# A change to a kernel

A Trainium2 kernel in Tile. Each change is traced through the code before it is run; then its result is given, and at the end why.

## The inputs

From the reference program:

~~~python
kernel_name = 'mk_seq_postln_d1_jaxref_r4_43dfb8'
~~~

The reference program's inputs, by name, type and shape:

~~~text
L0_attn_x: float32 [8, 1024, 256]
L0_attn_Wq: float32 [256, 1024]
L0_attn_bq: float32 [1024]
L0_attn_Wk: float32 [256, 1024]
L0_attn_bk: float32 [1024]
L0_attn_Wv: float32 [256, 1024]
L0_attn_bv: float32 [1024]
L0_attn_Wo: float32 [1024, 256]
L0_attn_bo: float32 [256]
L0_ffn_in_proj_w: float32 [768, 256]
L0_ffn_in_proj_b: float32 [768]
L0_ffn_out_proj_w: float32 [256, 256]
L0_ffn_out_proj_b: float32 [256]
L0_ffn_ln1_g: float32 [256]
L0_ffn_ln1_b: float32 [256]
L0_ffn_ln2_g: float32 [256]
L0_ffn_ln2_b: float32 [256]
L0_ffn_wg: float32 [256, 8]
L0_ffn_w1: float32 [8, 256, 1024]
L0_ffn_b1: float32 [8, 1024]
L0_ffn_w2: float32 [8, 1024, 256]
L0_ffn_b2: float32 [8, 256]
~~~

## The kernel

This version passes the check below. Parts that the changes do not touch are left out, as marked.

~~~python
from contextlib import ExitStack
import concourse.bass as bass
import concourse.tile as tile
from concourse import mybir
from concourse.masks import make_identity, make_upper_triangular
from concourse._compat import with_exitstack
FP = mybir.dt.float32
BF = mybir.dt.bfloat16
I32 = mybir.dt.int32
ET = mybir.EngineType
AF = mybir.ActivationFunctionType
ALU = mybir.AluOpType
AX = mybir.AxisListType
PSUM = bass.MemoryType.PSUM
P = 128
D = 256
DC = D // P
H1, C1 = 16, 64
HID = H1 * C1
L, N = 8, 1024
NT = L * N // P
NJ = N // P
# ... lines 23 to 25 left out
PB = P // L
HW2 = 64
RW = 2 * D + 1
EARLY = 2
# ... lines 30 to 32 left out
def fused_kernel(ctx: ExitStack, tc: tile.TileContext, a: dict, out: bass.AP):
    nc = tc.nc
    const = ctx.enter_context(tc.tile_pool(name="const", bufs=1))
    small = ctx.enter_context(tc.tile_pool(name="small", bufs=4))
    ident = const.tile([P, P], FP, name="ident")
    make_identity(nc, ident)
# ... lines 39 to 44 left out
    def norm_scalars(r, rs=None):
# ... lines 46 to 51 left out
        if rs is None:
# ... lines 53 to 55 left out
    both = ctx.enter_context(tc.tile_pool(name="both", bufs=1))
    share = {
        "wk": both.tile([P, DC, HID], FP, name="wk"),
        "wq": both.tile([P, DC, HID], FP, name="wq"),
        "wv": both.tile([P, DC, HID], FP, name="wv"),
        "bias": both.tile([P, 2, HID + 4 * E], FP, name="bias"),
        "V": both.tile([P, 2, H1, 4, 32], FP, name="V0"),
        "R": both.tile([P, 4, 8, C1], FP, name="R0"),
        "bqk": both.tile([P, 4], FP, name="bqk"),
        "in_b_v": both.tile([P, D + E], FP, name="row_in_b_v"),
        "wg": both.tile([P, DC, E], FP, name="wg"),
        "ww": both.tile([P, DC, 3, E], FP, name="ww"),
        "wrow": both.tile([P, 2, E], FP, name="wrow"),
        "mean": both.tile([P, E], FP, name="mean"),
        **{n: both.tile([P, DC], FP, name=f"col_{n}") for n in ("ln1_g", "ln1_b", "out_b")},
        "rep": both.tile([P, L, PB], BF, name="rep"),
        "other": both.tile([P, L, PB], BF, name="other"),
    }
    view = {
        "wi": share["wk"][:, :, : 3 * D + E],
        "x": [
            share["wq"].rearrange("p c (l d) -> p (c l) d", d=D),
            share["R"].rearrange("p c h i -> p (c h i)").rearrange("p (l d) -> p l d", d=D),
        ],
        "xT": share["wv"].rearrange("p c (b l n) -> p c b l n", l=L, n=PB),
        "qk": share["V"].rearrange("p j h u c -> p (j h u c)").rearrange("p (c w n) -> p c w n", c=DC, w=2),
# ... lines 82 to 85 left out
    V = matrix(share["V"], "j h u c")
    view["experts"] = [
        [matrix(share["wk"], "c f"), matrix(share["wq"], "c f")],
        [matrix(share["wv"], "c f"), matrix(share["bias"], "k f")[:, :FC, :]],
        [V[:, :FC, :], V[:, FC:, :]],
    ]
    phase_a(tc, a, ident, x1_d, norm_scalars, share, view)
# ... lines 93 to 102 left out
    phase_b(tc, a, ident, x1_d, rows_d, lg_d, keep, norm_scalars, share, view)
    phase_c(tc, a, ident, rows_d, keep, out, view)
# ... lines 105 to 123 left out
    nc.gpsimd.memset(new("quarter", [P, 1]), 0.25 * EPS)
def phase_a(tc, a, ident, x1_d, norm_scalars, share, view):
    nc = tc.nc
    G = 4
    NR = 4
    T0, TC = 352, 320
    own = slice(T0, T0 + TC)
    nb = TC // 32
    levels = {
        "A": [(16, 0, nb // 2)],
        "B": [(16, nb // 2, nb // 2)],
        "C": [(8, 0, 2 * nb)],
        "F": [(4, 0, 4 * nb), (2, 0, 8 * nb), (1, 0, 16 * nb), (0, 0, TC)],
    }
    both_heads = ((0, 0, 64, True), (1, 0, 64, True))
    last_heads = ((2, 0, 64, True), (3, 0, 64, True))
    whole = {0: both_heads, 1: last_heads, 2: tuple((h, 1, 32, True) for h in range(4))}
    plan = {
        0: whole,
        1: {0: both_heads, 2: ((0, 1, 32, True), (2, 0, 32, False), (3, 0, 32, False))},
        2: {
            1: ((2, 0, 32, False), (3, 0, 64, True)),
            2: ((0, 0, 32, False), (1, 0, 32, False), (2, 1, 32, True), (3, 1, 32, True)),
        },
        3: whole,
# ... lines 149 to 151 left out
    slot = {c: s for s, c in enumerate(chunk)}
    with (
        tc.tile_pool(name="aw", bufs=1) as wp,
        tc.tile_pool(name="ax", bufs=2) as xp,
        tc.tile_pool(name="aone", bufs=1) as op,
        tc.tile_pool(name="atok", bufs=2) as tp,
        tc.tile_pool(name="apair", bufs=3, space=PSUM) as pq,
        tc.tile_pool(name="aps", bufs=1, space=PSUM) as pps,
        tc.manual_schedule(),
    ):
# ... lines 162 to 180 left out
        for to, of, n in ((0, 0, 2), (2, 5, 3), (5, 2, 3)):
            nc.scalar.dma_start(bv[:, to : to + n], bv_c[:, of : of + n], allow_slow_non_contiguous=True)
# ... lines 183 to 193 left out
        )
        for u in range(4):
            r = slice(32 * u, 32 * u + 32)
            nc.vector.tensor_copy(sel[r], ident[r, None, r].to_broadcast([32, 4, 32]))
            nc.vector.tensor_copy(late[r], tri[r, r])
        HH = HID // 2
        lim = {}
        for n, big in (("hi", 3e38), ("lo", -3e38)):
            lim[n] = wp.tile([P, HH], BF, name=f"lim_{n}")
# ... lines 203 to 209 stand in the diff
        )
        nc.vector.tensor_scalar(minus, minus, odd, -1.0, ALU.mult, ALU.mult)
        NV = 2 * H1 - TC // C1
        Rs, Ls, Vs = [], [], []
        for i in range(2):
            Ls.append(wp.tile([P, 16, 4, 32], FP, name=f"L{i}"))
            R = wp.tile([P, 4, 8, C1], FP, name=f"R{i}") if i else share["R"]
            nc.gpsimd.memset(R, 0.0)
            Rs.append(R)
            V = wp.tile([P, NV, 4, 32], FP, name=f"V{i}") if i else share["V"].rearrange("p j h u c -> p (j h) u c")[:, :NV]
            nc.gpsimd.memset(V, 0.0)
            for aa in range(4):
                nc.gpsimd.memset(V[32 * aa : 32 * aa + 32, :, :, 8 * aa + 4 : 8 * aa + 5], 1.0)
            Vs.append(V)
        def preset(i):
            nc.vector.tensor_copy(Ls[i], minus[:, None, :, None].to_broadcast([P, 16, 4, 32]))
        preset(0)
        event = wp.tile([1, 1], FP, name="event")
        wait = mybir.DependencyInfo(mybir.DependencyClass.Sync, mybir.DependencyReason.DATA)
        nd = wp.tile([P, 2, HID], FP, name="nd")
        Ss = [wp.tile([P, 4, 2 * G, C1], FP, name=f"S{i}") for i in range(2)]
        nc.gpsimd.memset(Ss[0][:, :, 2 * G - 2 :, 0:32], 0.0)
        nc.gpsimd.memset(Ss[1][:, :, :3, 0:32], 0.0)
        part = {w: wp.tile([P, 2, TC // 2], FP, name=f"part{w}") for w in (16, 8, 4, 2, 1)}
# ... lines 234 to 239 stand in the diff
            k = state["k", t]
            cols = slice(half * 512, half * 512 + 512)
            ps = pps.tile([P, 512], FP, name="ps")
            for c in range(DC):
                nc.tensor.matmul(ps, xT_of[t][:, c, :], w["k"][:, c, cols], start=c == 0, stop=c == DC - 1)
            nc.vector.tensor_tensor(k[:, cols], ps, bias["k"][:, cols], ALU.add)
        def proj_v(t, half):
            if half == 0:
                state["vT", t] = op.tile([P, HID // P, P], FP, name="vT")
            vT = state["vT", t]
            ps = pps.tile([P, 512], FP, name="ps")
            for i in range(4):
                ch = 4 * half + i
# ... lines 253 to 260 left out
            nc.vector.tensor_tensor(
                vT[:, 4 * half : 4 * half + 4, :],
                ps.rearrange("p (i t) -> p i t", i=4),
                bv[:, 4 * half : 4 * half + 4, None].to_broadcast([P, 4, P]),
                ALU.add,
            )
        def spread_v(t, ww, half):
            src = state["vT", t].rearrange("p i (w u a b) -> p i w u a b", w=2, u=4, a=4)
            for qd in (2 * half, 2 * half + 1):
# ... lines 270 to 278 stand in the diff
            cols = slice(half * 512, half * 512 + 512)
            ps = pps.tile([P, 512], FP, name="ps")
            for c in range(DC):
                nc.tensor.matmul(ps, xT_of[t][:, c, :], w["q"][:, c, cols], start=c == 0, stop=c == DC - 1)
            nc.vector.scalar_tensor_tensor(
                qm[:, 0, cols], ps, C1**-0.5, bias["q"][:, cols], ALU.mult, ALU.add
            )
        def extrema(t, half):
            if half == 0:
                state["qm", t] = xp.tile([P, 2, HID], FP, name="qm")
            k = state["k", t]
            cols = slice(half * HH, half * HH + HH)
# ... lines 291 to 324 stand in the diff
        def gather(r):
            one = nc.gpsimd.memset(event, 0.0)
            for _, dma in state["moved"]:
                tc.add_manual_dep(one.ins, dma.ins.name, wait, reason="operands")
            state["ready", r % 2] = one, state["moved"]
        def scores(t, c, which):
            r = c // 2
            R, Lt = Rs[r % 2], Ls[r % 2]
            h0 = (c % 2) * G
            pair = [pq.tile([P, 2, 512], FP, name="pair") for _ in range(2)]
            bank = [pair[u // 2][:, u % 2, :] for u in range(4)]
            work = plan[c % 4][which]
            n = max(w[2] for w in work)
            starts, at = {}, 0
            for h, jb, m, mask in work:
                starts[h] = at
                at += 4 * m
            fill = [starts[w[0]] for w in work if w[3]]
            masked = [w[0] for w in work if w[3]]
            a0, a1 = fill[0], fill[-1] + 4 * n
            for h, jb, m, mask in sorted(work, key=lambda w: w[3]):
                if h == masked[0]:
                    for u in range(4):
                        pr = slice(32 * u, 32 * u + 32)
                        nc.tensor.matmul(
                            bank[u][:, a0:a1].rearrange("p (n i) -> p n i", i=n)[:, :, 0:32],
                            sel[pr].rearrange("p a j -> p (a j)"),
                            late[pr, None, :].to_broadcast([32, (a1 - a0) // n, 32]),
# ... lines 353 to 356 left out
                for u in range(4):
                    pr = slice(32 * u, 32 * u + 32)
                    one = nc.tensor.matmul(
                        bank[u][:, starts[h] : starts[h] + 4 * m].rearrange("p (b i) -> p b i", i=m),
                        Lt[pr, 2 * (h0 + h) + jb].rearrange("p a j -> p (a j)"),
                        R[pr, :, h0 + h, 64 - m :],
# ... lines 363 to 366 left out
                    ready, moved = state["ready", r % 2]
                    tc.add_manual_dep(one.ins, ready.ins.name, wait, reason="operands")
                    for part_, dma in moved:
                        if part_ is None or part_ == u:
                            tc.declare_no_dep(one.ins, dma.ins, reason="waited for by the event")
            es = spare.pop(0)
            for i in range(2):
                nc.scalar.activation(es[i][:, :, :at], pair[i][:, :, :at], AF.Exp)
            state["e", t, c, which] = es, starts
        def sums(t, c, which):
            ww, g = divmod(c, 4)
# ... lines 378 to 383 left out
            for h in heads:
# ... lines 385 to 389 left out
                spans.append((at, width))
                at += 4 * width
                for x, (k, (_, jb, n, _)) in enumerate(todo):
                    e, starts = state["e", t, c, k]
                    for u in range(4):
                        nc.tensor.matmul(
                            dst[32 * u : 32 * u + 32, :, width - n :],
                            Vs[ww][:, H1 * jb + v, u, :],
# ... lines 398 to 402 left out
            last = alone or which == 1 and g not in inner
            if not alone:
                spare.append(state.pop(("e", t, c, which))[0])
            if last:
                spare.append(state.pop(("e", t, c, 2))[0])
# ... lines 408 to 411 left out
            to = G * (g % 2) + heads[0]
            pieces = [(0, 2)] if spans[0][1] == spans[1][1] else [(0, 1), (1, 1)]
            for x, nh in pieces:
                start, width = spans[x]
                nc.scalar.copy(
                    S[:, :, to + x : to + x + nh, C1 - width :].rearrange("p b h i -> p h b i"),
# ... lines 418 to 421 left out
            if last and g % 2 == 1:
                state["back"] = ww, g
                if c != 1:
                    bring_back(t)
        def bring_back(t):
            ww, g = state["back"]
            S, h0 = Ss[g // 2], g * G
            tok = nd[64 * ww : 64 * ww + 64].rearrange("(x b) s f -> x b s f", b=4)
            Sx = S.rearrange("(x b) c h i -> x b c (h i)", b=8)
            cols = slice((h0 - G) * C1, (h0 + G) * C1)
            for b in range(4):
                nc.gpsimd.dma_start(tok[:, b, 0, cols], Sx[:, b, b, :])
            nc.gpsimd.dma_start(nd[64 * ww : 64 * ww + 64, 1, cols], Sx[:, 4])
        def token_v(t, ps):
            for i in range(2):
                nc.tensor.transpose(ps[:, (2 + i) * P : (3 + i) * P], state["vT", t][:, HID // P - 2 + i, :], ident)
            state["vt", t] = op.tile([P, TC], FP, name="vt")
            state["pv", t] = ps
        def token_v_more(t, ps, at):
            for x, (ch, r) in enumerate(((2, slice(96, 128)), (5, slice(0, 32)))):
                nc.tensor.matmul(
                    ps[:, at + 32 * x : at + 32 * x + 32],
                    state["vT", t][:, slot[ch], :],
                    ident[:, r],
# ... lines 446 to 448 left out
        def token_v_more_out(t, ps, at):
            for x in range(2):
                nc.scalar.copy(
                    state["vt", t][:, (TC - 32) * x : (TC - 32) * x + 32], ps[:, at + 32 * x : at + 32 * x + 32]
                )
        def token_v_out(t):
            nc.scalar.copy(state["vt", t][:, 32 : TC - 32], state["pv", t][:, 2 * P :])
        def token_row(row, level, second):
            w, b, nb = level
            if w:
                return row.rearrange("p (b z i) -> p b z i", z=2, i=w)[:, b : b + nb, second, :]
            return row
        def token_tiles(t, n):
            tiles = []
            flat, at = None, 0
            for w, b, nb in levels[n]:
                if w > 1:
                    if flat is None:
                        size = sum(x * x * y for x, _, y in levels[n] if x > 1)
                        flat = (tp if n != "F" else op).tile([P, size], FP, name="s" if n != "F" else "s4")
                    s = flat[:, at : at + nb * w * w].rearrange("p (b i j) -> p b i j", b=nb, i=w)
                    at += nb * w * w
                else:
                    s = part[w][:, 1, :]
                    s = s[:, :, None] if w else s
                tiles.append(s)
            state["s", t, n] = flat, tiles
        def token_scores(t, n):
            token_tiles(t, n)
            for level, s in zip(levels[n], state["s", t, n][1]):
                w = level[0]
                k, q = token_row(state["k", t][:, own], level, 0), token_row(state["qm", t][:, 0, own], level, 1)
# ... lines 481 to 487 stand in the diff
                m = token_row(state["qm", t][:, 1, own], level, 1)
# ... lines 489 to 496 stand in the diff
            for level, s in zip(levels[n], tiles):
# ... lines 498 to 512 stand in the diff
        def token_sums(t, n):
            for level, s in zip(levels[n], state["s", t, n][1]):
# ... lines 515 to 537 stand in the diff
            state["attT", t] = op.tile([P, HID // P, P], FP, name="attT")
            ps = pq.tile([P, 2, 512], FP, name="pair").rearrange("p a (c t) -> p (a c) t", t=P)
            for c in range(HID // P):
                nc.tensor.transpose(ps[:, c, :], state["att", t][:, c * P : (c + 1) * P], ident)
            nc.scalar.copy(state["attT", t], ps)
        def residual(t):
            xr = op.tile([P, D], FP, name="xr")
            nc.sync.dma_start(xr, x_d[:, t, :])
            state["xr", t] = xr
        def residual_bias(t):
# ... lines 548 to 550 left out
            ps = pps.tile([P, 512], FP, name="ps")
# ... lines 552 to 561 left out
        def output(t, half):
            attT, ps = state["attT", t], state["po", t]
            for c in range(4 * half, 4 * half + 4):
# ... lines 565 to 567 left out
            if half == 1:
# ... lines 569 to 571 left out
        def normal(t):
# ... lines 573 to 590 left out
        def lead_mask():
# ... lines 592 to 594 left out
            for h in range(2):
                r = slice(h * HW2, h * HW2 + PB)
                nc.vector.tensor_copy(rep[r], ident[r, None, r].to_broadcast([PB, L, PB]))
# ... lines 598 to 600 left out
        def lead_logits():
            def column(n):
                return share[n][:, :, None].to_broadcast([P, DC, E])
            ww, wg, mean, wrow = (share[n] for n in ("ww", "wg", "mean", "wrow"))
            ones = share["wk"][:, 0, HID - P :]
            nc.vector.memset(ones, 1.0)
            w = ww[:, :, 0, :]
# ... lines 608 to 612 left out
            nc.vector.tensor_tensor(w, w, mean[:, None, :].to_broadcast([P, DC, E]), ALU.subtract)
            nc.vector.tensor_copy(view["wi"][:, :, 3 * D :], w)
            nc.vector.tensor_tensor(ww[:, :, 1, :], w, column("out_b"), ALU.mult)
            nc.vector.tensor_tensor(ww[:, :, 2, :], wg, column("ln1_b"), ALU.mult)
            for c in range(DC):
                nc.tensor.matmul(
                    ps[:, 1, : 2 * E],
                    ones,
                    ww[:, c, 1:, :].rearrange("p k e -> p (k e)"),
# ... lines 622 to 626 left out
        def lead_turn(k):
            ps = pq.tile([P, 2, 512], FP, name="pair")
            for i in range(4):
                for c in range(DC):
                    n = 2 * (i % 2) + c
                    nc.tensor.transpose(
                        ps[:, i // 2, n * P : (n + 1) * P], view["x"][0][:, 4 * k + i, c * P : (c + 1) * P], ident
# ... lines 634 to 639 left out
        def lead_qk(c, which):
# ... lines 641 to 643 left out
            for half in range(2):
                for d in range(DC):
                    nc.tensor.matmul(
                        ps[:, half, :],
                        view["wi"][:, d, ch * P : (ch + 1) * P],
                        xT[:, d, half * 512 : half * 512 + 512],
# ... lines 650 to 659 left out
        def lead_v(k):
# ... lines 661 to 671 left out
            nc.vector.tensor_tensor(
                view["v"][:, 2 * k : 2 * k + 2, :],
                ps[:, :, : D + E],
                share["in_b_v"][:, None, :].to_broadcast([P, 2, D + E]),
# ... lines 676 to 686 left out
                (lead_v, 0),
                (lead_v, 1),
                (lead_qk, 1, 0),
                (lead_qk, 1, 1),
                (lead_v, 2),
                (lead_v, 3),
            ],
        }
        between = {
# ... lines 696 to 727 stand in the diff
                return
            which, fn, *args = job
            tt = t + {"+": 1, "": 0, "-": -1, "--": -2, "all": 0}[which]
            if 0 <= tt < NT or which == "all":
                fn(tt, *args)
        proj_k(0, 0)
        extrema(0, 0)
        proj_q(0, 0)
        products(0, 0)
        maxima(0, 0)
# ... lines 738 to 742 left out
        proj_v(0, 1)
        spread_v(0, 0, 0)
        spread_v(0, 0, 1)
        token_v(0, pps.tile([P, 512], FP, name="ps"))
        token_v_more(0, state["pv", 0], 0)
        token_v_more_out(0, state["pv", 0], 0)
        token_v_out(0)
        preset(1)
        extrema(0, 1)
# ... lines 752 to 757 stand in the diff
            live, more = t < NT, t + 1 < NT
# ... lines 759 to 766 stand in the diff
                    gather((c + 1) // 2 % 4)
                if live and c % 2 == 0 and c < 6:
                    build(t, c // 2 + 1)
                elif c == 6 and more:
                    build(t + 1, 0)
                if before is not None:
                    sums(*before)
                    before = None
                if c == 6 and t + 2 < NT:
# ... lines 776 to 778 left out
                for job in fill_a.get(c, ()):
                    side(t, job)
                for fn, *args in lead.get((t, c), ()):
# ... lines 782 to 784 left out
                for job in middle.get(c, ()):
                    side(t, job)
                side(t, between.get(c))
# ... lines 788 to 794 left out
                for job in fill_b.get(c, ()):
                    side(t, job)
        normal(NT - 1)
# ... lines 798 to 800 left out
def phase_b(tc, a, ident, x1_d, rows_d, lg_d, keep, norm_scalars, share, view):
    nc = tc.nc
    HW = 64
    B = P // L
    NB = P // B
    with (
        tc.tile_pool(name="bw", bufs=1) as wp,
        tc.tile_pool(name="bgroup", bufs=2) as gp,
        tc.tile_pool(name="bx", bufs=1) as xp,
        tc.tile_pool(name="bwork", bufs=2) as kp,
        tc.tile_pool(name="bsc", bufs=2, space=PSUM) as p2,
        tc.tile_pool(name="bps", bufs=1, space=PSUM) as p1,
        tc.tile_pool(name="bfill", bufs=3, space=PSUM) as pf,
        tc.manual_schedule(),
    ):
        wi, bqk, rep, other = view["wi"], share["bqk"], share["rep"], share["other"]
        ww, wrow = share["ww"], share["wrow"]
        rows = {"in_b_v": share["in_b_v"]}
        for n in ("out_b", "ln1_g", "ln1_b", "ln2_b"):
            rows[n] = wp.tile([P, D + E], FP, name=f"row_{n}")
            nc.scalar.dma_start(rows[n][:, :D], a[n].partition_broadcast(P))
# ... lines 822 to 830 left out
        G = {("x", 0): view["x"][0], ("x", 1): view["x"][1], ("qk", 0): view["qk"], ("v", 0): view["v"]}
# ... lines 832 to 835 left out
        def beside():
            ps = pf.tile([P, 512], FP, name="fill")
            for k in range(DC):
                for c in range(DC):
                    nc.tensor.matmul(
                        ps[:, k * E : (k + 1) * E],
                        outw[:, c, k * P : (k + 1) * P],
                        ww[:, c, 0, :],
# ... lines 844 to 850 left out
        def turn_x(j, l0):
# ... lines 852 to 855 left out
            for l in range(2):
                for c in range(DC):
                    n = 2 * l + c
                    nc.tensor.transpose(
                        ps[:, n * P : (n + 1) * P], G["x", j][:, l0 + l, c * P : (c + 1) * P], ident
                    )
            for l, copy in enumerate((nc.vector.tensor_copy, nc.scalar.copy)):
                copy(
                    G["xT", j][:, :, :, l0 + l, :],
                    ps[:, l * D : (l + 1) * D].rearrange("p (c b n) -> p c b n", c=DC, n=B),
                )
        def project_qk(j, c, which, half):
            xT = G["xT", j].rearrange("p c b l n -> p c (b l n)")
            cols = slice(half * 512, half * 512 + 512)
            ch = which * DC + c
            ps = pf.tile([P, 512], FP, name="fill")
            for d in range(DC):
                nc.tensor.matmul(
                    ps, wi[:, d, ch * P : (ch + 1) * P], xT[:, d, cols], start=d == 0, stop=d == DC - 1
                )
            nc.scalar.activation(
                G["qk", j][:, c, which, cols],
# ... lines 878 to 882 left out
        def project_v(j, b):
# ... lines 884 to 891 left out
            nc.vector.tensor_tensor(G["v", j][:, b, :], ps[:, : D + E], rows["in_b_v"], ALU.add)
            if b == NB - 1:
                move_logits(j)
        def move_logits(j):
            for l in range(L):
                nc.sync.dma_start(
                    lg_d[j].rearrange("(b n) l e -> l n b e", n=B)[l],
                    G["v", j][l * B : (l + 1) * B, :, D:],
# ... lines 900 to 902 left out
        def scores(j, c, ib):
# ... lines 904 to 906 left out
            for h in range(2):
                nc.tensor.matmul(
                    sc[:, h, :].rearrange("p (b k) -> p b k", b=4),
                    rep[prs[h]].rearrange("p l n -> p (l n)"),
                    other[prs[h]].rearrange("p l n -> p (l n)")[:, None, :].to_broadcast([HW, 4, P]),
# ... lines 912 to 915 left out
            for b in range(4):
                cols = slice((4 * ib + b) * P, (4 * ib + b + 1) * P)
                for h in range(2):
                    nc.tensor.matmul(
                        sc[:, h, b * P : (b + 1) * P],
                        qk[prs[h], c, 0, cols],
                        qk[prs[h], c, 1, cols],
# ... lines 923 to 927 left out
            nc.vector.tensor_reduce(mx, sc.rearrange("p h (b k) -> p (h b) k", b=4), AX.X, ALU.max)
# ... lines 929 to 932 left out
        def weights(state, half):
            sc, mx, s, sm = state
            for g in range(4 * half, 4 * half + 4):
                nc.scalar.activation(
                    s[:, g, :],
                    sc[:, g // 4, (g % 4) * P : (g % 4 + 1) * P],
                    AF.Exp,
# ... lines 940 to 942 left out
        def normed(state):
            sc, mx, s, sm = state
            nc.vector.reciprocal(sm, sm)
            nc.vector.tensor_tensor(s, s, sm[:, :, None].to_broadcast([P, 8, P]), ALU.mult)
        def turn_s(state):
            pt, s = state[0], state[2]
            for g in range(8):
                nc.tensor.transpose(pt[:, g // 4, (g % 4) * P : (g % 4 + 1) * P], s[:, g, :], ident)
# ... lines 951 to 953 left out
        def weighted(j, c, ib, sT):
# ... lines 955 to 968 left out
            nc.scalar.copy(
                G["oT", j][:, c, :, 64 * ib : 64 * ib + 64].rearrange("p l (b n) -> p b l n", n=B),
                ps.rearrange("p (b l n) -> p b l n", b=4, n=B),
            )
        def residual(j, l0):
            xb = kp.tile([P, 2, D], FP, name="xb")
            nc.gpsimd.tensor_tensor(
                xb, G["x", j][:, l0 : l0 + 2, :], rows["out_b"][:, None, :D].to_broadcast([P, 2, D]), ALU.add
            )
            G["xb", j, l0] = xb
        def output(j, l):
# ... lines 980 to 993 left out
            scalars.append(norm_scalars(r, G["rs", j][:, l : l + 1]))
        def normal(j, l0):
# ... lines 996 to 998 left out
            for l in range(2):
                mean, rs = sc[l]
                nc.vector.scalar_tensor_tensor(
                    y[:, l, :], r[:, l, :], mean, rows["ln1_g"][:, :D], ALU.subtract, ALU.mult
                )
                nc.vector.scalar_tensor_tensor(
                    y[:, l, :], y[:, l, :], rs, rows["ln1_b"][:, :D], ALU.mult, ALU.add
                )
            nc.gpsimd.tensor_tensor(
                yx[:, :, D:],
                G["x", j][:, l0 : l0 + 2, :],
                rows["ln2_b"][:, None, :D].to_broadcast([P, 2, D]),
# ... lines 1011 to 1013 left out
        def over_experts(v):
            return v[:, :, None].to_broadcast([P, L, E])
        def exps(j):
            lg = G["lg", j]
            nc.vector.tensor_tensor(lg, lg, over_experts(G["rs", j]), ALU.mult)
            nc.vector.tensor_tensor(lg, lg, wrow[:, None, 1, :].to_broadcast([P, L, E]), ALU.add)
            top = kp.tile([P, L], FP, name="top")
            nc.vector.tensor_reduce(top, lg, AX.X, ALU.max)
            nc.vector.tensor_tensor(lg, lg, over_experts(top), ALU.subtract)
            nc.scalar.activation(lg, lg, AF.Exp)
        def choice(j):
            lg = G["lg", j]
            total = kp.tile([P, L], FP, name="total")
            nc.vector.tensor_reduce(total, lg, AX.X, ALU.add)
            nc.vector.reciprocal(total, total)
            nc.vector.tensor_tensor(lg, lg, over_experts(total), ALU.mult)
            gate = kp.tile([P, L, 1], FP, name="gate")
            nc.vector.tensor_reduce(gate[:, :, 0], lg, AX.X, ALU.max)
            nc.sync.dma_start(rows_v[j][:, :, 2 * D :], gate, allow_slow_non_contiguous=True)
            rank = keep["rank"][:, None, :].to_broadcast([P, L, E])
            nc.vector.tensor_tensor(lg, lg, over_experts(gate[:, :, 0]), ALU.is_equal)
            nc.vector.tensor_tensor(lg, lg, rank, ALU.mult)
            nc.vector.tensor_reduce(red_v[:, j], lg, AX.X, ALU.max)
            nc.vector.tensor_tensor(hot_v[:, j], rank, over_experts(red_v[:, j]), ALU.is_equal)
        def load_expert(e, piece, w1=True):
            f0 = piece * 2 * P
            G["we", e, piece] = []
            for n in ("w1", "w2") if w1 else ("w2",):
                w = kp.tile([P, 2, D], FP, name=n)
                src = a["w1T" if n == "w1" else n][e, f0 : f0 + 2 * P, :]
                nc.sync.dma_start(w, src.rearrange("(c p) d -> p c d", p=P))
                G["we", e, piece].append(w)
# ... lines 1046 to 1073 left out
        def fills(j):
# ... lines 1075 to 1078 left out
            X = 0 <= j < E - EARLY
            def put(part, ok, fn, *args):
                if ok:
                    o[part].append((fn, *args))
            last = j == NJ
# ... lines 1084 to 1093 left out
            put(0, X, expert_bias, EARLY + j, 0)
            put(0, N, project_qk, nxt, 0, 0, 0)
            put(0, O, normal, prv, 0)
# ... lines 1097 to 1102 left out
            put(1, O, normal, prv, 2)
            put(1, O, output, prv, 4)
            put(1, X, expert_bias, EARLY + j, 1)
# ... lines 1106 to 1110 left out
            put(2, O, normal, prv, 4)
# ... lines 1112 to 1114 left out
            put(2, X, expert_bias, EARLY + j, 2)
# ... lines 1116 to 1118 left out
            put(2, O and not last, normal, prv, 6)
# ... lines 1120 to 1123 left out
            put(3, X, expert_bias, EARLY + j, 3)
            put(3, N, project_qk, nxt, 1, 1, 0)
            put(3, O, choice, prv)
            put(3, last, normal, prv, 6)
# ... lines 1128 to 1134 left out
        before = None
        for j in range(NJ + 1):
            parts = fills(j)
            for n in range(4):
                work = list(parts[n])
                def some(k):
                    for _ in range(k):
                        if work and not (n == 0 and before and work[0][0] is output):
                            fn, *args = work.pop(0)
                            fn(*args)
                live = 0 <= j < NJ
                e = {(NJ - 1, 1): EARLY, (NJ - 1, 2): EARLY + 2, (NJ, 0): EARLY + 1}.get((j, n))
                if e is not None:
                    for w, name in zip(view["experts"][e % 3], ("w1T", "w2")):
# ... lines 1149 to 1174 left out
def phase_c(tc, a, ident, rows_d, keep, out, view):
    nc = tc.nc
    ST = CAP // P
    Q = 4
    NQ = NT // Q
    with (
        tc.tile_pool(name="cone", bufs=1) as op,
        tc.tile_pool(name="cwork", bufs=4) as kp,
        tc.tile_pool(name="crow", bufs=6) as gp,
        tc.tile_pool(name="cnorm", bufs=3) as np_,
        tc.tile_pool(name="cp", bufs=3, space=PSUM) as pp,
        tc.tile_pool(name="cw", bufs=1, space=PSUM) as pw,
        tc.tile_pool(name="cq", bufs=4, space=PSUM) as pq,
        tc.manual_schedule(),
    ):
        hot, red, first, place = keep["hot"], keep["red"], keep["first"], keep["place"]
        flat = hot.rearrange("p e t -> p (e t)")
# ... lines 1192 to 1196 left out
        wait = mybir.DependencyInfo(mybir.DependencyClass.Sync, mybir.DependencyReason.DATA)
        def load(e, halves=(0, 1), behind=None):
            if 0 in halves:
                ex[e] = view["experts"][e % 3]
            for h in halves:
                fs = slice(h * FC // 2, (h + 1) * FC // 2)
                for w, n in zip(ex[e], ("w1T", "w2")):
                    one = nc.sync.dma_start(w[:, fs, :], a[n][e].rearrange("(c p) d -> p c d", p=P)[:, fs, :])
                    if behind is not None:
                        tc.add_manual_dep(one.ins, behind.ins.name, wait, reason="transfers in turn with the rows")
# ... lines 1207 to 1234 left out
        p_in = pp.tile([P, 512], FP, name="ps")
        nc.tensor.matmul(p_in, keep["before"], flat, start=True, stop=True)
        p_tot = pp.tile([P, 512], FP, name="ps")
        nc.tensor.matmul(p_tot, keep["ones"], flat, start=True, stop=True)
        slot = new("slot")
# ... lines 1240 to 1251 left out
        p_over = pp.tile([P, 512], FP, name="ps")
        nc.tensor.matmul(p_over[:, :NT], keep["before"], over, start=True, stop=True)
# ... lines 1254 to 1300 left out
        K, KD = 8, 2
        p_tok = pq.tile([P, 512], FP, name="pr")
        column = keep["column"]
        for k in range(NT // K):
# ... lines 1305 to 1319 left out
            both = np_.tile([P, K, 2, NT], BF, name="both")
# ... lines 1321 to 1359 left out
        def turned(q, pair):
            g = st["g", q]
            pt = pp.tile([P, 512], FP, name="ps")
            for i in range(2):
                for c in range(DC):
                    n = 2 * i + c
                    last = nc.tensor.transpose(
# ... lines 1367 to 1395 left out
        def spread(q, k, i, row):
            turn = q + 1 + k
            if turn not in moments:
                moments[turn] = kp.tile([P, 2, Q, 2], FP, name="mv"), set()
# ... lines 1400 to 1441 left out
        def normed(k, q):
            src, dst = st["zn"[k], q], np_.tile([P, Q, D], FP, name="no"[k])
# ... lines 1444 to 1455 left out
        def scatter(q, i):
# ... lines 1457 to 1459 left out
            one = nc.gpsimd.indirect_dma_start(
# ... lines 1461 to 1505 left out
    at = {n[len("L0_attn_") :]: x for n, x in v.items() if n.startswith("L0_attn_")}
# ... lines 1507 to 1530 left out
    aps = {
        n[len("in_") :]: nc.dram_tensor(n, w.shape, mybir.dt.from_np(w.dtype), kind="ExternalInput").ap()
        for n, w in arrays.items()
    }
# ... lines 1535 to 1539 left out
~~~

## The check

Each version is built for the chip and then run in the instruction-level simulator with its race detector on. The run must end, and the outputs must be finite and agree with the reference within bounds. A version can fail by a data race, a semaphore race, a deadlock, NaN or inf, wrong values, a read of memory that it has not written, or a refusal by the build. The simulator fills memory that was never written with NaN and refuses most reads of bytes that still belong to an earlier tile. Tile gives a tile its slot at its first write; tiles of one tag take their slots in the order in which the code first writes them, while other ready work may be reordered; a deadlock over slots is found when the kernel is built.

## Change 1, to the kernel above

~~~diff
--- before.py
+++ after.py
@@ -203,7 +203,7 @@
             nc.vector.memset(lim[n], big)
             nc.vector.memset(lim[n].rearrange("p (h c) -> p h c", c=C1)[:, :, 0:1], -big)
         odd = wp.tile([P, 1], FP, name="odd")
-        nc.vector.tensor_reduce(odd, ident.rearrange("p (t s) -> p s t", s=2)[:, 1, :], AX.X, ALU.add)
+        nc.vector.tensor_reduce(odd, ident.rearrange("p (t s b) -> p s t b", s=2, b=4)[:, 1], AX.XY, ALU.add)
         minus = wp.tile([P, 4], FP, name="minus")
         nc.vector.tensor_reduce(
             minus, ident.rearrange("p (u a e) -> p a u e", u=4, a=4), AX.XY, ALU.add
@@ -234,6 +234,10 @@
         corner = share["V"].rearrange("p j h u c -> p (j h u c)")[:, NV * P :].rearrange("p (s f) -> p s f", s=2)
         part[0] = corner
         state = {}
+        def shared(one):
+            state["last"] = one
+        def behind(one):
+            tc.add_manual_dep(one.ins, state["last"].ins.name, wait, reason="shared port")
         def proj_k(t, half):
             if half == 0:
                 state["k", t] = xp.tile([P, HID], FP, name="k")
@@ -270,9 +274,11 @@
                 r, at, n = qd // 2, H1 * (qd % 2), 8 - qd % 2 * (2 + qd // 2)
                 V = Vs[ww][:, at + r : at + r + 2 * n - 1 : 2].rearrange("p i u (a b) -> p i u a b", a=4)
                 for aa in range(4):
-                    nc.vector.tensor_copy(
-                        V[32 * aa : 32 * aa + 32, :, :, aa, 0:4],
-                        src[32 * qd : 32 * qd + 32, :n, ww, :, aa, :],
+                    shared(
+                        nc.vector.tensor_copy(
+                            V[32 * aa : 32 * aa + 32, :, :, aa, 0:4],
+                            src[32 * qd : 32 * qd + 32, :n, ww, :, aa, :],
+                        )
                     )
         def proj_q(t, half):
             qm = state["qm", t]
@@ -291,34 +297,33 @@
             hi = state["qm", t][:, 1, cols]
             nc.vector.tensor_tensor_scan(hi, lim["hi"], k[:, cols], 0.0, ALU.min, ALU.max)
             lo = op.tile([P, HH], FP, name="lo")
-            state["scan", t, half] = nc.vector.tensor_tensor_scan(lo, lim["lo"], k[:, cols], 0.0, ALU.max, ALU.min)
+            shared(nc.vector.tensor_tensor_scan(lo, lim["lo"], k[:, cols], 0.0, ALU.max, ALU.min))
             state["lo", t, half] = lo
         def products(t, half):
             qm = state["qm", t]
             cols = slice(half * HH, half * HH + HH)
             hi, lo = qm[:, 1, cols], state["lo", t, half]
-            nc.gpsimd.tensor_tensor(hi, hi, qm[:, 0, cols], ALU.mult)
+            behind(nc.gpsimd.tensor_tensor(hi, hi, qm[:, 0, cols], ALU.mult))
             nc.gpsimd.tensor_tensor(lo, lo, qm[:, 0, cols], ALU.mult)
         def maxima(t, half):
             hi, lo = state["qm", t][:, 1, half * HH : half * HH + HH], state["lo", t, half]
-            nc.vector.tensor_tensor(hi, hi, lo, ALU.max)
+            shared(nc.vector.tensor_tensor(hi, hi, lo, ALU.max))
         def build(t, r):
             ww, g = divmod(r, 2)
             cols = slice(g * 512, g * 512 + 512)
             tok = slice(64 * ww, 64 * ww + 64)
-            R = Rs[r % 2].rearrange("(x b s) c h i -> x b s c (h i)", b=4, s=2)
+            R = Rs[r % 2].rearrange("(y b) c h i -> y b c (h i)", b=4)
             q = state["qm", t][tok].rearrange("(x b) s f -> x b s f", b=4)
             moved = []
             for b in range(4):
-                for s in range(2):
-                    moved.append((None, nc.gpsimd.dma_start(R[:, b, s, b, :], q[:, b, s, cols])))
-            Lt = Ls[r % 2].rearrange("(u a b s) g c j -> u a b s g c j", u=4, a=4, b=4)
+                moved.append((None, nc.gpsimd.dma_start(R[:, b, b, :], q[:, b, :, cols])))
+            Lt = Ls[r % 2].rearrange("(u a s b) g c j -> u a s b g c j", u=4, a=4, s=2)
             k = state["k", t][tok].rearrange("(u a b) (g j) -> u a b g j", u=4, a=4, j=32)
             for u in range(4):
                 for aa in range(4):
-                    queue = nc.scalar if t + r == 0 and aa % 2 else nc.sync
+                    queue = nc.scalar if t + r == 0 and aa % 2 else nc.gpsimd if u == 3 and aa > 1 else nc.sync
                     one = queue.dma_start(
-                        Lt[u, aa, :, 0, :, aa, :], k[u, aa, :, 16 * g : 16 * g + 16, :]
+                        Lt[u, aa, 0, :, :, aa, :], k[u, aa, :, 16 * g : 16 * g + 16, :]
                     )
                     moved.append((u, one))
             state["moved"] = moved
@@ -481,7 +486,7 @@
                 if w > 1:
                     shape = [P, level[2], w, w]
                     k, q = k[:, :, None, :].to_broadcast(shape), q[:, :, :, None].to_broadcast(shape)
-                nc.vector.tensor_tensor(s, k, q, ALU.mult)
+                shared(nc.vector.tensor_tensor(s, k, q, ALU.mult))
         def token_less(t, n):
             for level, s in zip(levels[n], state["s", t, n][1]):
                 w = level[0]
@@ -489,8 +494,8 @@
                 if w > 1:
                     m = m[:, :, :, None].to_broadcast([P, level[2], w, w])
                 one = nc.gpsimd.tensor_tensor(s, s, m, ALU.subtract)
-                if n == "A" and t + 1 < NT:
-                    tc.add_manual_dep(one.ins, state["scan", t + 1, 0].ins.name, wait, reason="behind the scans")
+                if level is levels[n][0]:
+                    behind(one)
         def token_exp(t, n):
             flat, tiles = state["s", t, n]
             nc.scalar.activation(flat, flat, AF.Exp)
@@ -498,15 +503,19 @@
                 if level[0] < 2:
                     nc.scalar.activation(s, s, AF.Exp)
         def token_weigh(t, n):
-            for level, s in zip(levels[n], state["s", t, n][1]):
+            work = list(zip(levels[n], state["s", t, n][1]))
+            for level, s in work:
+                if level[0] > 1:
+                    nc.vector.tensor_reduce(token_place(level, 1), s, AX.X, ALU.add)
+            for level, s in work:
                 w, b, nb = level
                 v = token_row(state["vt", t], level, 0)
-                if w < 2:
+                if w > 1:
+                    to, v = s, v[:, :, None, :].to_broadcast([P, nb, w, w])
+                else:
                     num = part[w][:, 0, :]
-                    nc.vector.tensor_tensor(num[:, :, None] if w else num, s, v, ALU.mult)
-                    continue
-                nc.vector.tensor_reduce(token_place(level, 1), s, AX.X, ALU.add)
-                nc.vector.tensor_tensor(s, s, v[:, :, None, :].to_broadcast([P, nb, w, w]), ALU.mult)
+                    to = num[:, :, None] if w else num
+                shared(nc.vector.tensor_tensor(to, s, v, ALU.mult))
         def token_place(level, z):
             w, b, nb = level
             return part[w][:, z, :].rearrange("p (b i) -> p b i", i=w)[:, b : b + nb, :]
@@ -515,23 +524,24 @@
                 if level[0] > 1:
                     nc.vector.tensor_reduce(token_place(level, 0), s, AX.X, ALU.add)
         columns = (slice(0, T0), own, slice(T0 + TC, HID))
+        def complete(t):
+            both = nd[:, :, own]
+            nc.vector.tensor_tensor(both, both, corner, ALU.add)
+            for w, p in part.items():
+                if w == 0:
+                    continue
+                rows = both.rearrange("p s (b z i) -> p s b z i", z=2, i=w)[:, :, :, 1, :]
+                shared(
+                    nc.vector.tensor_tensor(rows, rows, p.rearrange("p s (b i) -> p s b i", i=w), ALU.add)
+                )
         def invert(t, n):
             if n == 0:
                 state["att", t] = op.tile([P, HID], FP, name="att")
-            att = state["att", t]
             cols = columns[n]
-            if n == 1:
-                both = nd[:, :, own]
-                nc.vector.tensor_tensor(both, both, corner, ALU.add)
-                for w, p in part.items():
-                    if w == 0:
-                        continue
-                    rows = both.rearrange("p s (b z i) -> p s b z i", z=2, i=w)[:, :, :, 1, :]
-                    nc.vector.tensor_tensor(rows, rows, p.rearrange("p s (b i) -> p s b i", i=w), ALU.add)
-            nc.vector.reciprocal(att[:, cols], nd[:, 1, cols])
+            nc.vector.reciprocal(state["att", t][:, cols], nd[:, 1, cols])
         def divide(t, n):
             att, cols = state["att", t], columns[n]
-            nc.vector.tensor_tensor(att[:, cols], att[:, cols], nd[:, 0, cols], ALU.mult)
+            shared(nc.vector.tensor_tensor(att[:, cols], att[:, cols], nd[:, 0, cols], ALU.mult))
         def store(t):
             nc.sync.dma_start(x1_d[t * P : (t + 1) * P, :], state["x1o", t])
         def turn(t):
@@ -696,32 +706,34 @@
             0: ("+", proj_k, 0), 1: ("+", proj_k, 1), 2: ("+", proj_q, 0), 3: ("+", proj_q, 1),
             4: ("+", proj_v, 0), 5: ("+", proj_v, 1), 6: ("all", output_v), 7: ("all", output_o),
         }
-        head = {
-            1: [("", token_less, "A"), ("", token_less, "B")],
-        }
         fill_a = {
             0: [("", spread_v, 1, 0), ("", spread_v, 1, 1)],
-            1: [("-", invert, 2), ("-", token_sums, "F")],
             2: [("-", residual)],
-            3: [("", bring_back), ("+", products, 0)],
-            5: [("", token_less, "C"), ("+", products, 1), ("-", residual_bias)],
-            6: [("--", normal), ("+", maxima, 1)],
+            3: [("", bring_back)],
+            5: [("-", residual_bias)],
+            6: [("", token_sums, "B"), ("+", token_scores, "A")],
         }
         middle = {
-            1: [("", token_exp, "A")],
-            2: [("", token_exp, "B")],
-            4: [("", token_exp, "F")],
+            0: [("", token_exp, "A")],
+            2: [("", token_exp, "F")],
+            4: [("", token_exp, "B")],
             6: [("", token_exp, "C")],
         }
         fill_b = {
-            0: [("+", extrema, 0)],
-            1: [("-", invert, 1), ("-", divide, 1)],
-            2: [("", token_scores, "F"), ("", token_less, "F"), ("", token_weigh, "A"), ("", token_weigh, "B")],
-            3: [("", token_sums, "A"), ("", token_sums, "B"), ("", token_scores, "C"), ("-", divide, 2)],
-            4: [("-", turn), ("+", maxima, 0), ("+", extrema, 1), ("", token_weigh, "F")],
-            5: [("+", spread_v, 0, 0), ("+", spread_v, 0, 1)],
-            6: [("", token_weigh, "C")],
-            7: [("", token_sums, "C"), ("+", token_scores, "A"), ("", invert, 0), ("+", token_scores, "B"), ("", divide, 0)],
+            0: [("", token_less, "F"), ("-", invert, 0), ("-", invert, 2), ("+", extrema, 0)],
+            1: [("-", complete), ("", token_weigh, "A")],
+            2: [
+                ("+", products, 0), ("", token_less, "B"),
+                ("-", invert, 1), ("", token_sums, "A"), ("-", divide, 0), ("-", divide, 1), ("-", divide, 2),
+            ],
+            3: [("", token_scores, "C"), ("+", extrema, 1), ("", token_weigh, "F")],
+            4: [
+                ("-", turn), ("+", products, 1), ("", token_less, "C"),
+                ("", token_sums, "F"), ("", token_weigh, "B"), ("+", maxima, 0),
+            ],
+            5: [("+", spread_v, 0, 0), ("+", spread_v, 0, 1), ("+", maxima, 1), ("--", normal)],
+            6: [("", token_weigh, "C"), ("+", token_less, "A"), ("", token_sums, "C"), ("+", token_scores, "F")],
+            7: [("+", token_scores, "B")],
         }
         def side(t, job):
             if job is None:
@@ -752,6 +764,8 @@
         products(0, 1)
         maxima(0, 1)
         token_scores(0, "A")
+        token_less(0, "A")
+        token_scores(0, "F")
         token_scores(0, "B")
         before = None
         for t in range(NT + 1):
@@ -759,8 +773,6 @@
             for c in range(8):
                 mixed = c % 4 in inner
                 first = inner[c % 4][0] == 0 if mixed else 0
-                for job in head.get(c, ()):
-                    side(t, job)
                 if live:
                     scores(t, c, 2)
                 if c % 2 == 1 and (live and c < 7 or more):
~~~

### Trace

1. The hunks in order.
 - `odd`: the view becomes `(t s b)` with s=2, b=4, reduced over XY into the [P,1] tile.
 - New `shared` and `behind`: `state["last"]` and a Sync edge to it.
 - `spread_v`: its copies are wrapped in `shared`.
 - `extrema`, `products`, `maxima`: wrapped; `state["scan", ...]` is gone.
 - `build`: R rows go from (x b s) to (y b), L rows from (u a b s) to (u a s b); R takes 4 DMAs in place of 8; some L loads move to the gpsimd queue.
 - `token_scores`, `token_less`, `token_weigh`: wrapped or reordered; they touch `s`, `s4`, `part`.
 - `invert` is split and `complete` added, on `nd`, `corner`, `part`.
 - Job tables: `head` removed, jobs moved; tags `lo`, `s`, `s4`, `att` are affected.
 - Prologue: `token_less(0,"A")` and `token_scores(0,"F")` added; the head loop is removed.

2. Row layout. Old R row was 8x+2b+s. New `R[:, b, b, :]` is row 4y+b with 512 columns, fed by `q[:, b, :, cols]` of shape [16,2,512]. With y=2x+s the row is 8x+4s+b. Element counts agree, 32·512 = 16·2·512. Partitions step in dim 0 only on both sides, as the Trainium skill's DMA page requires. `bring_back` has the same form: [64,512] from `Sx[:, 4]`, [16,4,512]. L: `Lt[u, aa, 0, :, :, aa, :]` is rows 32u+8aa+b, shape [4,16,32], matching k. The s=1 rows must hold -1: `odd` is 1 where (p//4)%2 is 1, for example p=4..7, and `minus` selects a by p//8%4. So L row 8a+4+b is -1 at c=a and meets the R row holding m at c=b. The contraction still gives k·q − m, so the layout closes.

3. `behind`. Does every call find `state["last"]`? The first is `products(0, 0)`, after `extrema(0, 0)` has called `shared`. Each edge points to an instruction already traced, so these edges alone form no cycle. `wait` is assigned above both functions. Nothing printed still reads `state["scan"]`. Closed.

4. Queues in `build`. Two L loads (u=3, aa=2 and 3) go to gpsimd. They are appended to `moved` as (3, one), and `gather` adds an edge to every entry of `moved`. The memset of `event` therefore still waits for all of them, and score matmuls wait for that memset. Closed.

5. Order of the jobs around `lo`. `lo = op.tile([P, HH], FP, name="lo")` comes from `aone` with bufs=1, so `lo` has one slot. Prologue: `extrema(0,0)`, `products(0,0)`, `maxima(0,0)`, then `extrema(0,1)`, `products(0,1)`, `maxima(0,1)`. Each half is finished before the next half's first write.

6. Loop trip t=0, new tables, for token block 1:
 - c=0 fill_b: `extrema(1,0)` writes lo(1,0).
 - c=2 fill_b: `products(1,0)` reads and writes it.
 - c=3 fill_b: `extrema(1,1)` creates lo(1,1) and scans into it.
 - c=4 fill_b: `products(1,1)`, then later `maxima(1,0)`.
 `maxima(1,0)` runs `nc.vector.tensor_tensor(hi, hi, lo, ALU.max)` with `lo = state["lo", 1, 0]`. Is lo(1,0) still live when lo(1,1) is first written? Yes: its last reader comes a whole c later. The old table had `("+", maxima, 0), ("+", extrema, 1)` in c=4, in that order.

7. What the single slot does with that. The scan writing lo(1,1) needs the slot of lo(1,0). That slot is free only once every accessor of lo(1,0), `maxima(1,0)` included, has completed. Both are Vector instructions under `tc.manual_schedule()`, and the printed order puts the scan first. The PSUM page of the Trainium skill states that VectorE's queue is strict FIFO. The scan waits for a later instruction of its own queue: a cycle. It recurs for every t with t+1 < NT, first at t=0, c=3. No omitted line could supply a slot, since the pool line and the tile call are both printed.

8. The other rotating tags.
 - `s` (bufs=2): C(t) at c=3 follows sums A at c=2; A(t+1) at c=6 follows `token_sums` B, earlier in the same list; B(t+1) at c=7 follows sums C at c=6. Clean.
 - `s4` (bufs=1): F(t+1) at c=6 follows sums F at c=4. Clean.
 - `att` (bufs=1): `invert(t-1,0)` at c=0 follows `turn(t-2)` at c=4 of the trip before. Clean.

9. `nd`. The divides of t−1 are in c=2 fill_b and `bring_back(t)` is in c=3 fill_a, so the old values are consumed first. The c=7 `sums` deferred in `before` runs at c=0 ahead of fill_b, where `invert(t-1,2)` reads. The lines that set `before` are left out; the order shown is consistent.

10. `part[1][:,1,:]` and `corner[:,1,:]`. `token_tiles` makes `s = part[w][:, 1, :]` for w<2, with one buffer. `token_scores(t+1,"F")` at c=6 of trip t overwrites the exponentials of t. `complete(t)` reads them only at c=1 of trip t+1, after `token_less(t+1,"F")` at c=0. So denominators take raw scores of the next block. At the first channel of a head inside `own`, for example column 384, `nd` from `S` is the memset 0. `hi` and `lo` both equal k0 there, so k0·q0 − m is exactly 0. No other level adds to a z=0 position. The denominator is 0 and `nc.vector.reciprocal` gives inf. Were the kernel to run, this would be a second fault.

11. Weighing. Two faults stand. The `lo` cycle (steps 6 and 7) is present on every schedule and is met while the kernel is built, before any value exists. The `part` and `corner` overwrite (step 10) would show as inf only in a run. The relayout, the edges and the other tags closed. The forecast is a deadlock over the single `lo` slot, between the `extrema(1,1)` scan and `maxima(1,0)`.

Verdict before the run: it deadlocks (chance of passing: 3 in 100).

### Result

The version deadlocked.

~~~text
DeadlockException: Deadlock detected!
Tile lo_692 (needed by I-693, InstTensorScalarPtr from kernel.py::300) is waiting for a slot of tag 'lo' (without tag= or offset=, a tile's tag is its name) of pool 'aone' (bufs=1); all of that tag's slots are held by lo_418.
Tile ps_892 (needed by I-893, InstMatmult from kernel.py::258) is waiting for a slot of tag 'ps' (without tag= or offset=, a tile's tag is its name) of pool 'aps' (bufs=1); all of that tag's slots are held by ps_785.
If the tiles on a line above must be live at the same time, raise bufs= for their tag or give some of them another tag.
  line 1548, in kernel: with tile.TileContext(nc) as tc:
~~~

## Trying a fix

Steps 6 and 7 found it: lo_692, needed by I-693, waits for the one `lo` slot in `aone`, held by lo_418; ps_892 behind ps_785 likely follows. Ordering `maxima` 0 before `extrema` 1 suffices without space. Step 10's overwrite needs F scored after `complete`.

~~~diff
--- before.py
+++ after.py
@@ -721,17 +721,17 @@
         }
         fill_b = {
-            0: [("", token_less, "F"), ("-", invert, 0), ("-", invert, 2), ("+", extrema, 0)],
-            1: [("-", complete), ("", token_weigh, "A")],
+            0: [("-", invert, 0), ("-", invert, 2), ("+", extrema, 0)],
+            1: [("-", complete), ("", token_scores, "F"), ("", token_less, "F"), ("", token_weigh, "A")],
             2: [
                 ("+", products, 0), ("", token_less, "B"),
                 ("-", invert, 1), ("", token_sums, "A"), ("-", divide, 0), ("-", divide, 1), ("-", divide, 2),
             ],
-            3: [("", token_scores, "C"), ("+", extrema, 1), ("", token_weigh, "F")],
+            3: [("", token_scores, "C"), ("+", maxima, 0), ("+", extrema, 1), ("", token_weigh, "F")],
             4: [
                 ("-", turn), ("+", products, 1), ("", token_less, "C"),
-                ("", token_sums, "F"), ("", token_weigh, "B"), ("+", maxima, 0),
+                ("", token_sums, "F"), ("", token_weigh, "B"),
             ],
             5: [("+", spread_v, 0, 0), ("+", spread_v, 0, 1), ("+", maxima, 1), ("--", normal)],
-            6: [("", token_weigh, "C"), ("+", token_less, "A"), ("", token_sums, "C"), ("+", token_scores, "F")],
+            6: [("", token_weigh, "C"), ("+", token_less, "A"), ("", token_sums, "C")],
             7: [("+", token_scores, "B")],
         }
@@ -766,5 +766,4 @@
         token_scores(0, "A")
         token_less(0, "A")
-        token_scores(0, "F")
         token_scores(0, "B")
         before = None
~~~

Each `lo` half now ends with its `maxima` before the next scan is written. F of block t is scored at c=1 after `complete` of t-1 and before its exponential at c=2, so `part` and `corner` keep their values; `s4` was released at c=4 of the trip before. No tile grows. The remaining risk lies in left-out lines, chiefly whether `vt` is complete before `token_weigh` A at c=1. Chance of passing: 82 in 100.

The patched version passed the check.

The run confirms that the build no longer deadlocks and that outputs agree; it was not on a chip. It does not test the F hunks alone, so the overwrite of step 10 rests on the code. The patch cures the slot cycle by order. It gives up scoring F a trip ahead, although only the levels of width 1 and 0 keep their scores in `part` and `corner`; with the job split, widths 4 and 2 could have stayed at c=6.

## Why change 1 failed

A tile takes its tag's slot at its first write, and with one slot that write waits for the last use of the tile before it. Under `tc.manual_schedule()` that use must not stand later in the same Vector queue. The rule comes from the pool's bufs=1 and the code's order. The kernel before the change was protected by `("+", maxima, 0), ("+", extrema, 1)` in that order at c=4.

For `part` and `corner`, made once, no slot check stands guard: a new trip's write must come after the old trip's last read. `invert` at c=1 used to read them before F was scored at c=2.

On a chip. The build stops while the instructions are being ordered, so no program exists and nothing reaches a chip.

The trace in hindsight. Steps 6 and 7 decided it, and the message confirms the `lo` slot.

Step 4 is false in one case: "Two L loads (u=3, aa=2 and 3) go to gpsimd". At t + r == 0 the test `aa % 2` comes first and sends aa=3 to `nc.scalar`, so one load goes to gpsimd there; from then on it is two. The closing through `moved` still holds.

Step 9 rested partly on left-out lines for `before`.

The second fault, in step 10, follows from the code, but no run showed it. The patched version scores F behind `("-", complete)` at c=1, so it lacks that fault too. The trace did not foresee the `ps` wait, which is likely only a consequence.

To carry over. When jobs are moved in a manually scheduled table, check for each tag with bufs=n that, whenever all n slots are held, the last use of at least one of the tiles that hold them is issued before the first write of the next tile where both are on one engine, and that no chain of waits leads from that use back to that write where they are on different engines. For tiles made once, check that the last reader precedes the next trip's overwrite.
